# A change to a kernel

A Trainium2 kernel in raw Bass. Each change is traced through the code before it is run; then its result is given, and at the end why.

## The inputs

From the reference program:

~~~python
kernel_name = 'mk_xattn_ffn_d1_seqx_r8_2f834d'
~~~

The reference program's inputs, by name, type and shape:

~~~text
x: float32 [32, 128, 128]
ctx_1024: float32 [32, 128, 128]
L0_xattn_wq_w: float32 [16, 128, 8]
L0_xattn_wq_b: float32 [16, 8]
L0_xattn_wk_w: float32 [16, 128, 8]
L0_xattn_wk_b: float32 [16, 8]
L0_xattn_wv_w: float32 [16, 128, 8]
L0_xattn_wv_b: float32 [16, 8]
L0_xattn_wo_w: float32 [128, 128]
L0_xattn_wo_b: float32 [128]
L0_ffn_norm_w: float32 [128]
L0_ffn_w1: float32 [512, 128]
L0_ffn_w3: float32 [512, 128]
L0_ffn_w2: float32 [128, 512]
L0_ffn_gate_w: float32 [8, 128]
L0_ffn_a1: float32 [8, 16, 128]
L0_ffn_b1: float32 [8, 512, 16]
L0_ffn_a3: float32 [8, 16, 128]
L0_ffn_b3: float32 [8, 512, 16]
L0_ffn_a2: float32 [8, 16, 512]
L0_ffn_b2: float32 [8, 128, 16]
~~~

## The kernel

This version passes the check below. Parts that the changes do not touch are left out, as marked.

~~~python
from contextlib import ExitStack
import concourse.bass as bass
from concourse import mybir
F32 = mybir.dt.float32
F32R = mybir.dt.float32r
BF16 = mybir.dt.bfloat16
U32 = mybir.dt.uint32
ALU = mybir.AluOpType
ACT = mybir.ActivationFunctionType
AX_X = mybir.AxisListType.X
BATCH, SEQ, D = 32, 128, 128
HEADS, DK = 16, 8
FF, EXPERTS, RANK, TOP = 512, 8, 16, 2
ER = EXPERTS * RANK
P = 128
TILES = 4
BLK = TILES * SEQ
BLOCKS = BATCH // TILES
CHUNKS = FF // P
LN_EPS, RMS_EPS = 1e-5, 1e-6
LORA_SCALE = 32.0 / 16.0
STEPS = [(0, 0), (1, 0), (0, 1), (1, 1), (2, 0), (3, 0), (2, 1), (3, 1)]
NSTEPS = len(STEPS)
SECOND = [STEPS.index((c, 1)) for c in range(CHUNKS)]
SILU_RING = 4
AHEAD = 2
TERMS = ((0, 0), (0, 1), (1, 0))
class Signal:
    def __init__(self, sem, per_block):
        self.sem, self.per_block = sem, per_block
    def of(self, block, n=None):
        return block * self.per_block + (self.per_block if n is None else n)
def build_program(nc: bass.Bass, x, ctx_t, wq, wq_b, wkv, wkv_b, wo_t, wo_b, norm_w, gate_t, w1_t, w3_t,
                  w2_t, a1_t, a3_t, a2_t, b1, b3, b2, head_mask, identity, expert_iota, out):
    with ExitStack() as ctx:
        def sb(name, shape, dt=F32):
            return ctx.enter_context(nc.sbuf_tensor(name, shape, dt))
        def psum(name):
            return ctx.enter_context(nc.psum_tensor(name, [P, BLK], F32))
        def sem(name):
            return ctx.enter_context(nc.semaphore(name))
        def signal(name, per_block=1):
            return Signal(sem(name), per_block)
# ... lines 44 to 54 left out
        ident = sb("ident", [P, P])
# ... lines 56 to 71 left out
        w2a2 = [sb("w2a2_hi", [P, CHUNKS, D + ER], F32R), sb("w2a2_lo", [P, CHUNKS, D + ER], F32R)]
        b2_raw = sb("b2_raw", [P, D])
        b2_split = [sb("b2_hi", [P, D], F32R), sb("b2_lo", [P, D], F32R)]
# ... lines 75 to 94 left out
        x1 = [sb(f"x1_{i}", [P, TILES, D]) for i in range(3)]
# ... lines 96 to 110 left out
        w_first = [sb(f"w_first{i}", [P, TILES]) for i in range(2)]
# ... lines 112 to 114 left out
        masks = [sb(f"masks{i}", [P, TOP, BLK]) for i in range(2)]
# ... lines 116 to 118 left out
        act_first = sb("act_first", [P, CHUNKS, BLK])
        act_second = sb("act_second", [P, CHUNKS, BLK])
        scaled = sb("scaled", [P, 2, BLK])
        b_split = [sb("b_hi", [P, CHUNKS, BLK], F32R), sb("b_lo", [P, CHUNKS, BLK], F32R)]
        z_split = [sb("z_hi", [P, CHUNKS, BLK], F32R), sb("z_lo", [P, CHUNKS, BLK], F32R)]
        v_parts = sb("v_parts", [P, 2, BLK])
        v = sb("v", [P, BLK])
        v_split = [sb("v_hi", [P, BLK], F32R), sb("v_lo", [P, BLK], F32R)]
        o_t = sb("o_t", [P, BLK])
        y = sb("y", [P, TILES, D])
        h1_ps = [psum("h1_ps0"), psum("h1_ps1")]
        h3_ps = [psum("h3_ps0"), psum("h3_ps1")]
        z_ps, b_ps = psum("z_ps"), psum("b_ps")
        even_ps, odd_ps = psum("even_ps"), psum("odd_ps")
        def xn_t_bank(n):
            return h1_ps[0] if n < AHEAD else z_ps
        def kv_bank(n, half):
            return h3_ps[half] if n < AHEAD else (b_ps, z_ps)[half]
        def q_bank(n):
            return h1_ps[1] if n < AHEAD else odd_ps
        ktv_bank, o_bank = z_ps, b_ps
        heads_bank = wo_bank = logits_bank = y_bank = even_ps
        tok_bank = out_bank = odd_ps
        mask_bank, ratio_bank, u_bank = h1_ps, h1_ps[0], h3_ps
        ident_in = sem("ident_in")
        qkv_w_in = sem("qkv_w_in")
        attn_w_in = sem("attn_w_in")
        lora_w_in = sem("lora_w_in")
        hidden_w_in = sem("hidden_w_in")
        down_w_in = sem("down_w_in")
        const_pool = sem("const_pool")
        ident_bf_ready = sem("ident_bf_ready")
        wo_ready = sem("wo_ready")
        nw_ready = sem("nw_ready")
        gate_w_ready = sem("gate_w_ready")
        w_hi_ready = sem("w_hi_ready")
        w_lo_ready = sem("w_lo_ready")
        x_loaded = [signal("x_loaded0", 16), signal("x_loaded1", 16)]
        ctx_loaded = signal("ctx_loaded", 16)
        stats_done = signal("stats_done")
        mv_done = signal("mv_done")
        var_done = signal("var_done")
        rstd_done = signal("rstd_done")
        shift_done = signal("shift_done")
        xn_done = signal("xn_done")
# ... lines 164 to 200 left out
        w_first_done = signal("w_first_done")
# ... lines 202 to 214 left out
        h1_mm = signal("h1_mm", NSTEPS)
        h3_mm = signal("h3_mm", NSTEPS)
        silu_done = signal("silu_done", NSTEPS)
        act_done = signal("act_done", NSTEPS)
        mask_scaled = signal("mask_scaled")
        scaled_done = signal("scaled_done", CHUNKS - 1)
        scaled_last = signal("scaled_last")
        total_pair = signal("total_pair")
        total_done = signal("total_done", 2)
        b_hi_done = signal("b_hi_done", CHUNKS - 1)
        b_lo_pair = signal("b_lo_pair")
        b_lo_done = signal("b_lo_done", 2)
        z_hi_done = signal("z_hi_done", CHUNKS - 1)
        z_lo_pair = signal("z_lo_pair")
        z_lo_done = signal("z_lo_done", 2)
        a2z_mm = signal("a2z_mm")
        a2b_mm = signal("a2b_mm")
        v_part_done = signal("v_part_done", 2)
        v_done = signal("v_done")
        v_hi_done = signal("v_hi_done")
        v_lo_done = signal("v_lo_done")
        o_t_mm = signal("o_t_mm")
        o_t_done = signal("o_t_done")
        y_mm = signal("y_mm")
        y_done = signal("y_done")
        stored = signal("stored", 16)
        def tile4(ap):
            return ap[:].rearrange("p (t d) -> p t d", t=TILES)
        def flat(ap):
            return ap[:].rearrange("p t d -> p (t d)")
        def as_f32(ap):
            return ap.bitcast(F32)
        PARTS = (slice(0, 2), slice(2, 3), slice(3, 4))
        QKV_W_IN, ATTN_W_IN, LORA_W_IN, HIDDEN_W_IN, DOWN_W_IN = 4 * 16, 3 * 16, 5 * 16, 4 * 16, 3 * 16
        block = ctx.enter_context(nc.Block())
        @block.sync
        def _(sp):
            def load_x(n):
                if n >= 2:
                    sp.wait_ge(x1_done.sem, x1_done.of(n - 2))
                sp.dma_start(flat(x_in[n % 2]), x[:, n * BLK:(n + 1) * BLK]).then_inc(x_loaded[n % 2].sem, 16)
            def load_ctx(n):
                if n - 1 < AHEAD:
                    sp.wait_ge(kv_mm.sem, kv_mm.of(n - 1))
                else:
                    sp.wait_ge(ctx_lo_done.sem, ctx_lo_done.of(n - 1 - AHEAD))
                sp.dma_start(ctx_in[:], ctx_t[:, n * BLK:(n + 1) * BLK]).then_inc(ctx_loaded.sem, 16)
            def store(n):
                sp.wait_ge(y_done.sem, y_done.of(n))
                sp.dma_start(out[:, n * BLK:(n + 1) * BLK], flat(y)).then_inc(stored.sem, 16)
            load_x(0)
            sp.dma_start(wkv_sb[:], wkv).then_inc(qkv_w_in, 16)
            sp.dma_start(ident[:], identity).then_inc(ident_in, 16)
            sp.dma_start(wq_sb[:], wq).then_inc(qkv_w_in, 16)
            sp.dma_start(mask_sb[:], head_mask).then_inc(attn_w_in, 16)
            sp.dma_start(wo_raw[:], wo_t).then_inc(attn_w_in, 16)
            load_x(1)
            sp.dma_start(w13_raw[:, 0, :], w1_t).then_inc(hidden_w_in, 16)
            sp.dma_start(w13_raw[:, 1, :], w3_t).then_inc(hidden_w_in, 16)
            load_ctx(1)
            sp.dma_start(w2a2_raw[:, :, 0:D], w2_t.rearrange("(c p) d -> p c d", p=P)).then_inc(down_w_in, 16)
            sp.dma_start(w2a2_raw[:, :, D:D + ER], a2_t.rearrange("(c p) e -> p c e", p=P)).then_inc(down_w_in, 16)
            sp.dma_start(b2_raw[:], b2).then_inc(down_w_in, 16)
            load_x(2)
            load_ctx(2)
            for b in range(BLOCKS):
                if b + 3 < BLOCKS:
                    load_x(b + 3)
                    load_ctx(b + 3)
                if b > 0:
                    store(b - 1)
            store(BLOCKS - 1)
            sp.wait_ge(stored.sem, stored.of(BLOCKS - 1))
        @block.tensor
        def _(pe):
            def turn(dst, src):
                for t in range(TILES):
                    mm = nc.tensor.transpose(dst[:, t * P:(t + 1) * P], src(t), ident[:])
                return mm
            def by_tile(dst, stationary, moving, n=P):
                for t in range(TILES):
                    mm = nc.tensor.matmul(dst[:, t * n:(t + 1) * n], stationary(t), moving(t), start=True, stop=True)
                return mm
            def turn_x(n):
                if n >= AHEAD + 1:
                    pe.wait_ge(v_part_done.sem, v_part_done.of(n - 3, 1))
                elif n == 1:
                    pe.wait_ge(xn_t_done.sem, xn_t_done.of(0))
                pe.wait_ge(xn_done.sem, xn_done.of(n))
                turn(xn_t_bank(n), lambda t: xn[:, t, :]).then_inc(xn_t_mm.sem, 1)
            def keys_values_ahead(n, half):
                if n > 0:
                    pe.wait_ge(kv_done.sem, kv_done.of(n - 1, half + 1))
                pe.wait_ge(ctx_loaded.sem, ctx_loaded.of(n))
                for j in range(2):
                    t = 2 * half + j
                    mm = nc.tensor.matmul(kv_bank(n, half)[:, j * 2 * P:(j + 1) * 2 * P],
                                          ctx_in[:, t * SEQ:(t + 1) * SEQ], wkv_sb[:], start=True, stop=True)
                mm.then_inc(kv_mm.sem, 1)
            def keys_values(n, half):
                if half == 0:
                    pe.wait_ge(ctx_hi_done.sem, ctx_hi_done.of(n - AHEAD))
                    pe.wait_ge(ctx_lo_done.sem, ctx_lo_done.of(n - AHEAD))
                    if n >= AHEAD + 1:
                        pe.wait_ge(v_part_done.sem, v_part_done.of(n - 3))
                else:
                    pe.wait_ge(xn_t_done.sem, xn_t_done.of(n))
                for j in range(2):
                    t = 2 * half + j
                    for i, (w, m) in enumerate(TERMS):
                        mm = nc.tensor.matmul(kv_bank(n, half)[:, j * 2 * P:(j + 1) * 2 * P],
                                              ctx_split[m][:, t * SEQ:(t + 1) * SEQ], wkv_split[w][:],
                                              start=(i == 0), stop=(i == 2))
                mm.then_inc(kv_mm.sem, 1)
            def queries(n):
                if n >= AHEAD + 1:
                    pe.wait_ge(o_t_done.sem, o_t_done.of(n - 3))
                elif n == AHEAD:
                    pe.wait_ge(t_lo_done.sem, t_lo_done.of(0))
                elif n == 1:
                    pe.wait_ge(q_t_done.sem, q_t_done.of(0))
                pe.wait_ge(xn_t_done.sem, xn_t_done.of(n))
                nc.tensor.matmul(q_bank(n)[:], wq_sb[:], xn_t[:], start=True, stop=True).then_inc(q_mm.sem, 1)
            def keys_times_values(n):
                pe.wait_ge(kv_done.sem, kv_done.of(n))
                if n == 1:
                    pe.wait_ge(ktv_done.sem, ktv_done.of(0))
                by_tile(ktv_bank, lambda t: kv[:, t, 0:P], lambda t: kv[:, t, P:2 * P]).then_inc(ktv_mm.sem, 1)
            def attention_out(n):
                pe.wait_ge(q_t_done.sem, q_t_done.of(n))
                pe.wait_ge(ktv_done.sem, ktv_done.of(n))
                if n == 1:
                    pe.wait_ge(o_shifted.sem, o_shifted.of(0))
                by_tile(o_bank, lambda t: q_t[:, t * P:(t + 1) * P], lambda t: ktv[:, t, :]).then_inc(o_mm.sem, 1)
            def turn_heads(n):
                pe.wait_ge(heads_done.sem, heads_done.of(n))
                if n > 0:
                    pe.wait_ge(logits_done.sem, logits_done.of(n - 1))
                turn(heads_bank, lambda t: heads[:, t, :]).then_inc(heads_t_mm.sem, 1)
            def project(n):
                pe.wait_ge(heads_t_done.sem, heads_t_done.of(n))
                by_tile(wo_bank, lambda t: heads_t[:, t * P:(t + 1) * P], lambda t: wo_sb[:]).then_inc(wo_mm.sem, 1)
            def turn_tok(n):
                if n + 1 < BLOCKS:
                    if n >= 1:
                        pe.wait_ge(q_t_done.sem, q_t_done.of(n + 1))
                else:
                    pe.wait_ge(o_t_done.sem, o_t_done.of(n - 2))
                pe.wait_ge(tok_done.sem, tok_done.of(n))
                turn(tok_bank, lambda t: tok[:, t, :]).then_inc(tok_t_mm.sem, 1)
            def gate(n):
                if n >= 2:
                    pe.wait_ge(y_done.sem, y_done.of(n - 2))
                else:
                    pe.wait_ge(x1_done.sem, x1_done.of(n))
                pe.wait_ge(tok_t_done.sem, tok_t_done.of(n))
                by_tile(logits_bank, lambda t: tok_t[:, t * P:(t + 1) * P], lambda t: gate_sb[:], EXPERTS)\
                    .then_inc(logits_mm.sem, 1)
            def spread_masks(n):
                for k in range(TOP):
                    if n == 0:
                        pe.wait_ge((xn_t_done, q_t_done)[k].sem, (xn_t_done, q_t_done)[k].of(1))
                    else:
                        pe.wait_ge(silu_done.sem, silu_done.of(n - 1, 7 + k))
                    pe.wait_ge(spread_done.sem, spread_done.of(n, k + 1))
                    by_tile(mask_bank[k], lambda t: spread[:, k, t].rearrange("p e r -> p (e r)"),
                            lambda t: ident_bf[:]).then_inc(masks_mm.sem, 1)
            def turn_ratio(n):
                pe.wait_ge(masks_done.sem, masks_done.of(n, 1))
                pe.wait_ge(e_gap_done.sem, e_gap_done.of(n))
                turn(ratio_bank, lambda t: e_gap[:, t:t + 1].to_broadcast([P, P])).then_inc(ratio_mm.sem, 1)
            def lora_in(n, s):
                if n == 0:
                    pe.wait_ge(kv_done.sem, kv_done.of(1, s + 1))
                else:
                    pe.wait_ge(act_done.sem, act_done.of(n - 1, 7 + s))
                if s == 0:
                    pe.wait_ge(t_hi_done.sem, t_hi_done.of(n))
                    pe.wait_ge(t_lo_done.sem, t_lo_done.of(n))
                for i, (w, m) in enumerate(TERMS):
                    mm = nc.tensor.matmul(u_bank[s][:], a13[w][:, s, :], t_split[n % 2][m][:], start=(i == 0),
                                          stop=(i == 2))
                mm.then_inc(u_mm.sem, 1)
            def hidden(b, n, halves=(0, 1)):
                c, k = STEPS[n]
                cols = slice(c * P, (c + 1) * P)
                for s in halves:
# ... lines 402 to 420 left out
                    for i, (w, m) in enumerate(((0, 0), (1, 0), (0, 1))):
                        if s == 0 and n == 0 and m == 1:
                            pe.wait_ge(um_first_lo.sem, um_first_lo.of(b))
                        mm = nc.tensor.matmul(banks[n % 2][:], b13[w][:, s, cols], um[k][m][:, s, :], start=False,
                                              stop=(i == 2), skip_group_check=True)
                    mm.then_inc(done.sem, 1)
            def a2_product(b, c, k):
                if c == 0:
# ... lines 429 to 432 left out
                    else:
                        pe.wait_ge(v_part_done.sem, v_part_done.of(b - 1))
                bank, split, lo_pair, lo_done, done = ((z_ps, z_split, z_lo_pair, z_lo_done, a2z_mm),
                                                       (b_ps, b_split, b_lo_pair, b_lo_done, a2b_mm))[k]
                if c < 2:
                    pe.wait_ge(lo_pair.sem, lo_pair.of(b))
                else:
                    pe.wait_ge(lo_done.sem, lo_done.of(b, c - 1))
                for i, (w, m) in enumerate(TERMS):
                    mm = nc.tensor.matmul(bank[:], w2a2[w][:, c, D:D + ER], split[m][:, c, :],
                                          start=(c == 0 and i == 0), stop=(c == CHUNKS - 1 and i == 2),
                                          skip_group_check=True)
                if c == CHUNKS - 1:
                    mm.then_inc(done.sem, 1)
            def w2_product(b, c):
                if c == 0:
                    if b + 1 < BLOCKS:
                        pe.wait_ge(t_hi_done.sem, t_hi_done.of(b + 1))
                        pe.wait_ge(t_lo_done.sem, t_lo_done.of(b + 1))
                    else:
                        pe.wait_ge(o_t_done.sem, o_t_done.of(b - 1))
                for i, (w, m) in enumerate(TERMS):
                    nc.tensor.matmul(out_bank[:], w2a2[w][:, c, 0:D], z_split[m][:, c, :], start=(c == 0 and i == 0),
                                     stop=False, skip_group_check=True)
            def b2_product(b):
                pe.wait_ge(v_hi_done.sem, v_hi_done.of(b))
                pe.wait_ge(v_lo_done.sem, v_lo_done.of(b))
                for i, (w, m) in enumerate(TERMS):
                    mm = nc.tensor.matmul(out_bank[:], b2_split[w][:], v_split[m][:], start=False, stop=(i == 2),
                                          skip_group_check=True)
                mm.then_inc(o_t_mm.sem, 1)
            def tail(b):
                pe.wait_ge(o_t_done.sem, o_t_done.of(b))
                if b + 2 < BLOCKS:
                    pe.wait_ge(x1_done.sem, x1_done.of(b + 2))
                elif b + 1 < BLOCKS:
                    pe.wait_ge(logits_done.sem, logits_done.of(b + 1))
                else:
                    pe.wait_ge(y_done.sem, y_done.of(b - 1))
                turn(y_bank, lambda t: o_t[:, t * P:(t + 1) * P]).then_inc(y_mm.sem, 1)
            pe.wait_ge(qkv_w_in, QKV_W_IN)
            keys_values_ahead(0, 0)
            pe.wait_ge(ident_in, 16)
            turn_x(0)
            keys_values_ahead(0, 1)
# ... lines 478 to 499 left out
            for b in range(BLOCKS):
# ... lines 501 to 535 left out
                a2_product(b, 0, 1)
                a2_product(b, 0, 0)
                a2_product(b, 1, 1)
                a2_product(b, 1, 0)
                if late:
                    spread_masks(b + 1)
                w2_product(b, 0)
                w2_product(b, 1)
                if late:
                    lora_in(b + 1, 0)
                    lora_in(b + 1, 1)
                a2_product(b, 2, 1)
                a2_product(b, 2, 0)
                if late:
                    w2_product(b, 2)
                    turn_ratio(b + 1)
                a2_product(b, 3, 1)
                a2_product(b, 3, 0)
                if not late:
                    w2_product(b, 2)
                w2_product(b, 3)
            b2_product(BLOCKS - 1)
            tail(BLOCKS - 1)
        @block.scalar
        def _(sc):
            def normalise(dst, src, scale, bias, done):
                for t in range(TILES):
                    op = nc.scalar.activation(dst[:, t, :], src[:, t, :], ACT.Identity, bias=bias[:, t:t + 1],
                                              scale=scale[:, t:t + 1])
                op.then_inc(done.sem, 1)
            def normal_x(n):
                sc.wait_ge(shift_done.sem, shift_done.of(n))
                normalise(xn, x_in[n % 2], rstd, shift, xn_done)
            def x_turned(n):
                sc.wait_ge(xn_t_mm.sem, xn_t_mm.of(n))
                nc.scalar.copy(xn_t[:], xn_t_bank(n)[:]).then_inc(xn_t_done.sem, 1)
            def ctx_high(n):
                sc.wait_ge(ctx_loaded.sem, ctx_loaded.of(n))
                sc.wait_ge(kv_mm.sem, kv_mm.of(n - 1))
                nc.scalar.copy(ctx_split[0][:], ctx_in[:]).then_inc(ctx_hi_done.sem, 1)
            def queries(n):
                sc.wait_ge(q_mm.sem, q_mm.of(n))
                nc.scalar.activation(q_t[:], q_bank(n)[:], ACT.Identity, bias=bq_sb[:, 0:1]).then_inc(q_t_done.sem, 1)
            def exp_o(n):
                sc.wait_ge(o_shifted.sem, o_shifted.of(n))
                nc.scalar.activation(e_o[:], e_o[:], ACT.Exp).then_inc(o_exp.sem, 1)
            def heads_turned(n):
                sc.wait_ge(heads_t_mm.sem, heads_t_mm.of(n))
                nc.scalar.copy(heads_t[:], heads_bank[:]).then_inc(heads_t_done.sem, 1)
            def normal_tok(n):
                sc.wait_ge(shift2_done.sem, shift2_done.of(n))
                normalise(tok, x1[n % 3], rstd2, shift2, tok_done)
            def tok_turned(n):
                sc.wait_ge(tok_t_mm.sem, tok_t_mm.of(n))
                nc.scalar.copy(t_split[n % 2][0][:], tok_bank[:]).then_inc(t_hi_done.sem, 1)
                nc.scalar.copy(tok_t[:], tok_bank[:]).then_inc(tok_t_done.sem, 1)
            def exp_gap(n):
                sc.wait_ge(gap_done.sem, gap_done.of(n))
                nc.scalar.activation(e_gap[:], gap[:], ACT.Exp).then_inc(e_gap_done.sem, 1)
            def spread_onehot(n, k):
                done = (onehot_done, onehot_diff)[k]
                sc.wait_ge(done.sem, done.of(n))
                src = onehot[:, 2 * k].unsqueeze(3).to_broadcast([P, TILES, EXPERTS, RANK])
                nc.scalar.copy(spread[:, k], src).then_inc(spread_done.sem, 1)
            def mask(n, k):
                sc.wait_ge(masks_mm.sem, masks_mm.of(n, k + 1))
                if n >= 2:
                    sc.wait_ge(v_part_done.sem, v_part_done.of(n - 2, k + 1))
                nc.scalar.copy(masks[n % 2][:, k, :], mask_bank[k][:]).then_inc(masks_done.sem, 1)
            def ratio_turned(n):
                sc.wait_ge(ratio_mm.sem, ratio_mm.of(n))
                if n >= 1:
                    sc.wait_ge(scaled_done.sem, scaled_done.of(n - 1))
                    sc.wait_ge(scaled_last.sem, scaled_last.of(n - 1))
                nc.scalar.copy(ratio[:], ratio_bank[:]).then_inc(ratio_done.sem, 1)
            def um_high(n, k):
                sc.wait_ge(umf_done.sem, umf_done.of(n, 2 * k + 2))
                nc.scalar.copy(um[k][0][:], umf[k][:]).then_inc(um_hi_done.sem, 1)
            def silu_step(b, n):
                sc.wait_ge(h1_mm.sem, h1_mm.of(b, n + 1))
                nc.scalar.activation(silu[:, n % SILU_RING, :], h1_ps[n % 2][:], ACT.Silu).then_inc(silu_done.sem, 1)
            def b_high(b, part):
                sc.wait_ge(act_done.sem, act_done.of(b, SECOND[part + 1] + 1))
                nc.scalar.copy(b_split[0][:, PARTS[part], :], act_second[:, PARTS[part], :]).then_inc(b_hi_done.sem, 1)
            def z_high(b, part):
                if part == 0:
                    sc.wait_ge(total_pair.sem, total_pair.of(b))
                else:
                    sc.wait_ge(total_done.sem, total_done.of(b, part))
                nc.scalar.copy(z_split[0][:, PARTS[part], :], act_first[:, PARTS[part], :]).then_inc(z_hi_done.sem, 1)
            def v_high(b):
                sc.wait_ge(v_done.sem, v_done.of(b))
                nc.scalar.copy(v_split[0][:], v[:]).then_inc(v_hi_done.sem, 1)
            def output_t(b):
                sc.wait_ge(o_t_mm.sem, o_t_mm.of(b))
                nc.scalar.copy(o_t[:], out_bank[:]).then_inc(o_t_done.sem, 1)
            sc.dma_start(ctx_in[:], ctx_t[:, 0:BLK]).then_inc(ctx_loaded.sem, 16)
            sc.dma_start(bkv_sb[:], wkv_b.partition_broadcast(P)).then_inc(qkv_w_in, 16)
            sc.dma_start(bq_sb[:], wq_b).then_inc(qkv_w_in, 16)
# ... lines 635 to 657 left out
            sc.wait_ge(down_w_in, DOWN_W_IN)
            nc.scalar.copy(w2a2[0][:], w2a2_raw[:]).then_inc(w_hi_ready, 1)
            spread_onehot(0, 0)
            spread_onehot(0, 1)
            exp_gap(0)
            nc.scalar.activation(b2_split[0][:], b2_raw[:], ACT.Identity, scale=LORA_SCALE).then_inc(w_hi_ready, 1)
            mask(0, 0)
            mask(0, 1)
            nc.scalar.copy(wkv_split[0][:], wkv_sb[:]).then_inc(w_hi_ready, 1)
            um_high(0, 0)
            ratio_turned(0)
            um_high(0, 1)
            ctx_high(2)
            for b in range(BLOCKS):
# ... lines 672 to 695 left out
                silu_step(b, 5)
                if b + 3 < BLOCKS:
                    ctx_high(b + 3)
                silu_step(b, 6)
                silu_step(b, 7)
                b_high(b, 1)
                if late:
                    spread_onehot(b + 1, 0)
                    spread_onehot(b + 1, 1)
                b_high(b, 2)
                z_high(b, 1)
                z_high(b, 2)
                if late:
                    mask(b + 1, 0)
                    mask(b + 1, 1)
                    exp_gap(b + 1)
                if early:
                    exp_o(b + 2)
                if late:
                    um_high(b + 1, 0)
                    ratio_turned(b + 1)
                    um_high(b + 1, 1)
            v_high(BLOCKS - 1)
            output_t(BLOCKS - 1)
        @block.vector
        def _(ve):
            def moments(src, st, mean_var, st_sig, mv_sig, n):
                for t in range(TILES):
                    op = nc.vector.bn_stats(st[:, t, :], src[:, t, :])
                op.then_inc(st_sig.sem, 1)
                ve.wait_ge(st_sig.sem, st_sig.of(n))
                nc.vector.memset(carrier[:], 0.0)
                for t in range(TILES):
                    op = nc.vector.bn_aggr(mean_var[:, t, :], st[:, t, :])
                op.then_inc(mv_sig.sem, 1)
            def normalise(dst, src, mean_var, rs, rstd_sig, n, done):
                ve.wait_ge(rstd_sig.sem, rstd_sig.of(n))
                for t in range(TILES):
                    op = nc.vector.tensor_scalar(dst[:, t, :], src[:, t, :], mean_var[:, t, 0:1], rs[:, t:t + 1],
                                                 ALU.subtract, ALU.mult)
                op.then_inc(done.sem, 1)
            def moments_x(n):
                ve.wait_ge(x_loaded[n % 2].sem, x_loaded[n % 2].of(n // 2))
                if n > 0:
                    ve.wait_ge(shift_done.sem, shift_done.of(n - 1))
                moments(x_in[n % 2], stats, mv, stats_done, mv_done, n)
            def keys_values(n, half):
                ve.wait_ge(kv_mm.sem, kv_mm.of(n, half + 1))
                nc.vector.tensor_tensor(kv[:, 2 * half:2 * half + 2, :],
                                        kv_bank(n, half)[:].rearrange("p (t d) -> p t d", t=2),
                                        bkv_sb[:].unsqueeze(1).to_broadcast([P, 2, 2 * P]), ALU.add)\
                    .then_inc(kv_done.sem, 1)
            def mask_ktv(n):
                ve.wait_ge(ktv_mm.sem, ktv_mm.of(n))
                nc.vector.tensor_tensor(ktv[:], tile4(ktv_bank), mask_sb[:].unsqueeze(1).to_broadcast([P, TILES, P]),
                                        ALU.mult).then_inc(ktv_done.sem, 1)
            def shift_o(n):
                ve.wait_ge(o_mm.sem, o_mm.of(n))
                o = o_bank[:].rearrange("p (g k) -> p g k", k=DK)
                nc.vector.tensor_reduce(top_o[:], o, AX_X, ALU.max).then_inc(top_o_done.sem, 1)
                ve.wait_ge(top_o_done.sem, top_o_done.of(n))
                if n > 0:
                    ve.wait_ge(heads_done.sem, heads_done.of(n - 1))
                nc.vector.tensor_tensor(e_o[:], o, top_o[:].unsqueeze(2).to_broadcast([P, TILES * HEADS, DK]),
                                        ALU.subtract).then_inc(o_shifted.sem, 1)
            def sum_exp(n):
                ve.wait_ge(o_exp.sem, o_exp.of(n))
                nc.vector.tensor_reduce(sum_o[:], e_o[:], AX_X, ALU.add).then_inc(sum_o_done.sem, 1)
                ve.wait_ge(sum_o_done.sem, sum_o_done.of(n))
                nc.vector.reciprocal(rec_o[:], sum_o[:]).then_inc(rec_o_done.sem, 1)
            def residual(n):
                ve.wait_ge(wo_mm.sem, wo_mm.of(n))
                nc.vector.tensor_tensor(x1[n % 3][:], tile4(wo_bank), x_in[n % 2][:], ALU.add).then_inc(x1_done.sem, 1)
            def moments_x1(n):
                ve.wait_ge(x1_done.sem, x1_done.of(n))
                moments(x1[n % 3], stats2, mv2, stats2_done, mv2_done, n)
            def tok_low(n):
                ve.wait_ge(t_hi_done.sem, t_hi_done.of(n))
                ve.wait_ge(tok_t_done.sem, tok_t_done.of(n))
                nc.vector.tensor_tensor(t_split[n % 2][1][:], tok_bank[:], as_f32(t_split[n % 2][0][:]), ALU.subtract)\
                    .then_inc(t_lo_done.sem, 1)
            def top_logits(n):
                ve.wait_ge(logits_mm.sem, logits_mm.of(n))
                nc.vector.tensor_copy(flat(logits), logits_bank[:, 0:TILES * EXPERTS]).then_inc(logits_done.sem, 1)
                ve.wait_ge(logits_done.sem, logits_done.of(n))
                nc.vector.memset(carrier[:], 0.0)
                for t in range(TILES):
                    op = nc.vector.max(top_l[:, t, :], logits[:, t, :])
                op.then_inc(top_l_done.sem, 1)
                ve.wait_ge(top_l_done.sem, top_l_done.of(n))
                nc.vector.tensor_tensor(gap[:], top_l[:, :, 1], top_l[:, :, 0], ALU.subtract).then_inc(gap_done.sem, 1)
            def onehots(n):
                for t in range(TILES):
                    op = nc.vector.max_index(top_i[:, t, :], top_l[:, t, :], logits[:, t, :])
                op.then_inc(top_i_done.sem, 1)
                ve.wait_ge(top_i_done.sem, top_i_done.of(n))
                for k in range(TOP):
                    op = nc.vector.tensor_tensor(onehot[:, k], iota_sb[:].unsqueeze(1).to_broadcast([P, TILES, EXPERTS]),
                                                 top_i[:, :, k:k + 1].to_broadcast([P, TILES, EXPERTS]), ALU.is_equal)
                op.then_inc(onehot_done.sem, 1)
                ve.wait_ge(onehot_done.sem, onehot_done.of(n))
                nc.vector.tensor_tensor(onehot[:, 2], onehot[:, 1], onehot[:, 0], ALU.subtract)\
                    .then_inc(onehot_diff.sem, 1)
            def first_weight(n):
                ve.wait_ge(e_gap_done.sem, e_gap_done.of(n))
                nc.vector.tensor_scalar(den[:], e_gap[:], 1.0, None, ALU.add).then_inc(den_done.sem, 1)
                ve.wait_ge(den_done.sem, den_done.of(n))
                nc.vector.reciprocal(w_first[n % 2][:], den[:]).then_inc(w_first_done.sem, 1)
            def mask_u(n, k):
                if n > 0 and k == 1:
                    ve.wait_ge(um_diff_lo.sem, um_diff_lo.of(n - 1))
                ve.wait_ge(masks_done.sem, masks_done.of(n, k + 1))
                for s in range(2):
                    ve.wait_ge(u_mm.sem, u_mm.of(n, s + 1))
                    nc.vector.tensor_tensor(umf[k][:, s, :], u_bank[s][:], masks[n % 2][:, k, :], ALU.mult)\
                        .then_inc(umf_done.sem, 1)
            def um_low(n):
                ve.wait_ge(um_hi_done.sem, um_hi_done.of(n, 1))
                nc.vector.tensor_tensor(um[0][1][:], umf[0][:], as_f32(um[0][0][:]), ALU.subtract)\
                    .then_inc(um_first_lo.sem, 1)
            def act_step(b, n):
                c, k = STEPS[n]
                if b > 0 and k == 0 and c < 2:
                    ve.wait_ge(z_lo_pair.sem, z_lo_pair.of(b - 1))
                if b > 0 and k == 1 and c < 2:
                    ve.wait_ge(b_lo_pair.sem, b_lo_pair.of(b - 1))
                if b > 0 and k == 1 and c == 2:
                    ve.wait_ge(scaled_done.sem, scaled_done.of(b - 1))
                ve.wait_ge(silu_done.sem, silu_done.of(b, n + 1))
                ve.wait_ge(h3_mm.sem, h3_mm.of(b, n + 1))
                nc.vector.tensor_tensor((act_first, act_second)[k][:, c, :], silu[:, n % SILU_RING, :],
                                        h3_ps[n % 2][:], ALU.mult).then_inc(act_done.sem, 1)
            def scale_last(b):
                ve.wait_ge(total_pair.sem, total_pair.of(b))
                ve.wait_ge(act_done.sem, act_done.of(b))
                nc.vector.tensor_tensor(scaled[:, 1, :], act_second[:, 3, :], ratio[:], ALU.mult)\
                    .then_inc(scaled_last.sem, 1)
            def total(b, c):
                if c == 2:
                    ve.wait_ge(scaled_done.sem, scaled_done.of(b))
                else:
                    ve.wait_ge(scaled_last.sem, scaled_last.of(b))
                nc.vector.tensor_tensor(act_first[:, c, :], act_first[:, c, :], scaled[:, c - 2, :], ALU.add)\
                    .then_inc(total_done.sem, 1)
            def b_low(b, part):
                ve.wait_ge(b_hi_done.sem, b_hi_done.of(b, part + 1))
                nc.vector.tensor_tensor(b_split[1][:, PARTS[part], :], act_second[:, PARTS[part], :],
                                        as_f32(b_split[0][:, PARTS[part], :]), ALU.subtract).then_inc(b_lo_done.sem, 1)
            def z_low(b, part):
                ve.wait_ge(z_hi_done.sem, z_hi_done.of(b, part + 1))
                nc.vector.tensor_tensor(z_split[1][:, PARTS[part], :], act_first[:, PARTS[part], :],
                                        as_f32(z_split[0][:, PARTS[part], :]), ALU.subtract).then_inc(z_lo_done.sem, 1)
            def v_part(b, k):
                done = (a2z_mm, a2b_mm)[k]
                ve.wait_ge(done.sem, done.of(b))
                if k == 1:
                    ve.wait_ge(mask_scaled.sem, mask_scaled.of(b))
                elif b > 0:
                    ve.wait_ge(v_done.sem, v_done.of(b - 1))
                nc.vector.tensor_tensor(v_parts[:, k, :], (z_ps, b_ps)[k][:], masks[b % 2][:, k, :], ALU.mult)\
                    .then_inc(v_part_done.sem, 1)
            def v_sum(b):
                ve.wait_ge(v_part_done.sem, v_part_done.of(b))
                nc.vector.tensor_tensor(v[:], v_parts[:, 0, :], v_parts[:, 1, :], ALU.add).then_inc(v_done.sem, 1)
            def v_low(b):
                ve.wait_ge(v_hi_done.sem, v_hi_done.of(b))
                nc.vector.tensor_tensor(v_split[1][:], v[:], as_f32(v_split[0][:]), ALU.subtract)\
                    .then_inc(v_lo_done.sem, 1)
            def finish(b):
                ve.wait_ge(y_mm.sem, y_mm.of(b))
                ve.wait_ge(w_first_done.sem, w_first_done.of(b))
                if b > 0:
                    ve.wait_ge(stored.sem, stored.of(b - 1))
                for t in range(TILES):
                    op = nc.vector.scalar_tensor_tensor(out=y[:, t, :], in0=y_bank[:, t * P:(t + 1) * P],
                                                        scalar=w_first[b % 2][:, t:t + 1], in1=x1[b % 3][:, t, :],
                                                        op0=ALU.mult, op1=ALU.add)
                op.then_inc(y_done.sem, 1)
            def low(i, split, raw, scale):
                ve.wait_ge(w_hi_ready, i + 1)
                if scale is None:
                    op = nc.vector.tensor_tensor(split[1][:], raw[:], as_f32(split[0][:]), ALU.subtract)
                else:
                    op = nc.vector.scalar_tensor_tensor(out=split[1][:], in0=raw[:], scalar=scale,
                                                        in1=as_f32(split[0][:]), op0=ALU.mult, op1=ALU.subtract)
                op.then_inc(w_lo_ready, 1)
            moments_x(0)
            ve.wait_ge(ident_in, 16)
            nc.vector.tensor_copy(ident_bf[:], ident[:]).then_inc(ident_bf_ready, 1)
            normalise(xn, x_in[0], mv, rstd, rstd_done, 0, xn_done)
            ve.wait_ge(qkv_w_in, QKV_W_IN)
# ... lines 887 to 891 left out
            nc.vector.scalar_tensor_tensor(out=wo_sb[:], in0=bo_sb[:], scalar=1.0 / HEADS, in1=wo_raw[:],
                                           op0=ALU.mult, op1=ALU.add).then_inc(wo_ready, 1)
            ve.wait_ge(xn_t_mm.sem, xn_t_mm.of(0))
            normalise(xn, x_in[1], mv, rstd, rstd_done, 1, xn_done)
            shift_o(0)
            ve.wait_ge(lora_w_in, LORA_W_IN)
            nc.vector.tensor_scalar(nw_sb[:], nw_raw[:], (1.0 + RMS_EPS) ** -0.5, None, ALU.mult).then_inc(nw_ready, 1)
            sum_exp(0)
            keys_values(1, 0)
            keys_values(1, 1)
            ve.wait_ge(nw_ready, 1)
            nc.vector.tensor_scalar(gate_sb[:], gate_raw[:], nw_sb[:, 0:1], None, ALU.mult).then_inc(gate_w_ready, 1)
            residual(0)
            moments_x1(0)
# ... lines 906 to 923 left out
            for b in range(BLOCKS):
# ... lines 925 to 948 left out
                if early:
                    shift_o(b + 2)
                if late:
                    onehots(b + 1)
                act_step(b, 6)
                act_step(b, 7)
                scale_last(b)
                total(b, 2)
                total(b, 3)
                b_low(b, 1)
                b_low(b, 2)
                z_low(b, 1)
                z_low(b, 2)
                if late:
                    mask_u(b + 1, 0)
                if early:
                    sum_exp(b + 2)
                if late:
                    um_low(b + 1)
                    mask_u(b + 1, 1)
                    first_weight(b + 1)
                v_part(b, 0)
                v_part(b, 1)
            v_sum(BLOCKS - 1)
            v_low(BLOCKS - 1)
            finish(BLOCKS - 1)
        @block.gpsimd
        def _(pool):
            def inverse_root(mean_var, var_out, neg, rs, sh, var_sig, rstd_sig, shift_sig, n, eps):
                nc.gpsimd.tensor_tensor(neg[:], mean_var[:, :, 0], minus_one[:], ALU.mult)
                nc.gpsimd.tensor_tensor(var_out[:], mean_var[:, :, 1], eps[:], ALU.add).then_inc(var_sig.sem, 1)
                pool.wait_ge(var_sig.sem, var_sig.of(n))
                nc.gpsimd.tensor_tensor(rs[:], var_out[:], minus_half[:], ALU.pow).then_inc(rstd_sig.sem, 1)
                pool.wait_ge(rstd_sig.sem, rstd_sig.of(n))
                nc.gpsimd.tensor_tensor(sh[:], neg[:], rs[:], ALU.mult).then_inc(shift_sig.sem, 1)
            def rstd_x(n):
                pool.wait_ge(mv_done.sem, mv_done.of(n))
                if n > 0:
                    pool.wait_ge(xn_done.sem, xn_done.of(n - 1))
                inverse_root(mv, var_eps, neg_mean, rstd, shift, var_done, rstd_done, shift_done, n, eps_ln)
            def rstd_x1(n):
                pool.wait_ge(mv2_done.sem, mv2_done.of(n))
                if n > 0:
                    pool.wait_ge(tok_done.sem, tok_done.of(n - 1))
                inverse_root(mv2, var_eps2, neg_mean2, rstd2, shift2, var2_done, rstd2_done, shift2_done, n, eps_rms)
            def ctx_low(n):
                pool.wait_ge(ctx_hi_done.sem, ctx_hi_done.of(n - AHEAD))
                nc.gpsimd.tensor_tensor(ctx_split[1][:], ctx_in[:], as_f32(ctx_split[0][:]), ALU.subtract)\
                    .then_inc(ctx_lo_done.sem, 1)
            def norm_heads(n):
                pool.wait_ge(rec_o_done.sem, rec_o_done.of(n))
                nc.gpsimd.tensor_tensor(heads[:].rearrange("p t (h k) -> p (t h) k", k=DK), e_o[:],
                                        rec_o[:].unsqueeze(2).to_broadcast([P, TILES * HEADS, DK]), ALU.mult)\
                    .then_inc(heads_done.sem, 1)
            def um_low(n):
                pool.wait_ge(um_hi_done.sem, um_hi_done.of(n))
                nc.gpsimd.tensor_tensor(um[1][1][:], umf[1][:], as_f32(um[1][0][:]), ALU.subtract)\
                    .then_inc(um_diff_lo.sem, 1)
            def scale_mask(b):
                pool.wait_ge(umf_done.sem, umf_done.of(b))
                pool.wait_ge(ratio_done.sem, ratio_done.of(b))
                nc.gpsimd.tensor_tensor(masks[b % 2][:, 1, :], masks[b % 2][:, 1, :], ratio[:], ALU.mult)\
                    .then_inc(mask_scaled.sem, 1)
            def v_sum(b):
                pool.wait_ge(v_part_done.sem, v_part_done.of(b))
                nc.gpsimd.tensor_tensor(v[:], v_parts[:, 0, :], v_parts[:, 1, :], ALU.add).then_inc(v_done.sem, 1)
            def v_low(b):
                pool.wait_ge(v_hi_done.sem, v_hi_done.of(b))
                nc.gpsimd.tensor_tensor(v_split[1][:], v[:], as_f32(v_split[0][:]), ALU.subtract)\
                    .then_inc(v_lo_done.sem, 1)
            def scale_step(b, c):
                if c == 0 and b > 0:
                    pool.wait_ge(total_done.sem, total_done.of(b - 1))
                pool.wait_ge(act_done.sem, act_done.of(b, SECOND[c] + 1))
                nc.gpsimd.tensor_tensor(scaled[:, c % 2, :], act_second[:, c, :], ratio[:], ALU.mult)\
                    .then_inc(scaled_done.sem, 1)
            def total_first(b):
                pool.wait_ge(scaled_done.sem, scaled_done.of(b, 2))
                nc.gpsimd.tensor_tensor(act_first[:, 0:2, :], act_first[:, 0:2, :], scaled[:], ALU.add)\
                    .then_inc(total_pair.sem, 1)
            def b_low(b):
                pool.wait_ge(b_hi_done.sem, b_hi_done.of(b, 1))
                nc.gpsimd.tensor_tensor(b_split[1][:, PARTS[0], :], act_second[:, PARTS[0], :],
                                        as_f32(b_split[0][:, PARTS[0], :]), ALU.subtract).then_inc(b_lo_pair.sem, 1)
            def z_low(b):
                pool.wait_ge(z_hi_done.sem, z_hi_done.of(b, 1))
                nc.gpsimd.tensor_tensor(z_split[1][:, PARTS[0], :], act_first[:, PARTS[0], :],
                                        as_f32(z_split[0][:, PARTS[0], :]), ALU.subtract).then_inc(z_lo_pair.sem, 1)
            nc.gpsimd.memset(eps_ln[:], LN_EPS)
            nc.gpsimd.memset(eps_rms[:], LN_EPS * RMS_EPS / (1.0 + RMS_EPS))
# ... lines 1039 to 1070 left out
_OUT = "out_dram"
def kernel(**inputs):
# ... lines 1073 to 1077 left out
    def heads_side_by_side(w):
        return w.transpose(1, 0, 2).reshape(D, HEADS * DK)
# ... lines 1080 to 1101 left out
    for name, value in arrays.items():
        value = np.ascontiguousarray(value)
        feed[f"in_{name}_dram"] = value
        args.append(nc.dram_tensor(f"in_{name}_dram", value.shape, mybir.dt.from_np(value.dtype), kind="ExternalInput").ap())
    args.append(nc.dram_tensor(_OUT, (SEQ, BATCH * D), F32, kind="ExternalOutput").ap())
# ... lines 1107 to 1110 left out
~~~

## The check

Each version is built for the chip and then run in the instruction-level simulator with its race detector on. The run must end, and the outputs must be finite and agree with the reference within bounds. A version can fail by a data race, a semaphore race, a deadlock, NaN or inf, wrong values, a read of memory that it has not written, or a refusal by the build. The simulator fills memory that was never written with NaN and refuses most reads of bytes that still belong to an earlier tile. The race detector takes semaphore waits and drains, with what follows from them, as order. Queue order serves between TensorE's matmuls and transposes, except in the row-tile case below; on another engine it does not order a compute instruction's write after an earlier compute instruction's read, whatever the distance. It also counts as data races, when nothing orders them, two engines on one PSUM bank and 32-partition quadrant, reads included; two matmuls from different row tiles of one tiling mode into one bank and quadrant; and two Pool instructions in which different Q7 cores both read or both write the same 16 partitions, the cores being counted from each operand's start partition. A wait on an engine's compute instruction covers its earlier compute instructions. Most reads of SBUF or PSUM bytes last written under another tensor's name are refused, padding included.

## Change 1, to the kernel above

~~~diff
--- before.py
+++ after.py
@@ -139,6 +139,7 @@
         ktv_bank, o_bank = z_ps, b_ps
         heads_bank = wo_bank = logits_bank = y_bank = even_ps
         tok_bank = out_bank = odd_ps
+        last_out, last_turned = (odd_ps, h1_ps[0]), (even_ps, h3_ps[0])
         mask_bank, ratio_bank, u_bank = h1_ps, h1_ps[0], h3_ps
         ident_in = sem("ident_in")
         qkv_w_in = sem("qkv_w_in")
@@ -238,6 +239,15 @@
         y_mm = signal("y_mm")
         y_done = signal("y_done")
         stored = signal("stored", 16)
+        last_v_part = sem("last_v_part")
+        last_v = sem("last_v")
+        last_v_hi = sem("last_v_hi")
+        last_v_lo = sem("last_v_lo")
+        last_o_t_mm = sem("last_o_t_mm")
+        last_o_t = sem("last_o_t")
+        last_y_mm = sem("last_y_mm")
+        last_y = sem("last_y")
+        last_stored = sem("last_stored")
         def tile4(ap):
             return ap[:].rearrange("p (t d) -> p t d", t=TILES)
         def flat(ap):
@@ -245,6 +255,10 @@
         def as_f32(ap):
             return ap.bitcast(F32)
         PARTS = (slice(0, 2), slice(2, 3), slice(3, 4))
+        LAST = BLOCKS - 1
+        HALF = BLK // 2
+        def half(i):
+            return slice(i * HALF, (i + 1) * HALF)
         QKV_W_IN, ATTN_W_IN, LORA_W_IN, HIDDEN_W_IN, DOWN_W_IN = 4 * 16, 3 * 16, 5 * 16, 4 * 16, 3 * 16
         block = ctx.enter_context(nc.Block())
         @block.sync
@@ -283,8 +297,12 @@
                     load_ctx(b + 3)
                 if b > 0:
                     store(b - 1)
-            store(BLOCKS - 1)
-            sp.wait_ge(stored.sem, stored.of(BLOCKS - 1))
+            for i in range(2):
+                sp.wait_ge(last_y, i + 1)
+                sp.dma_start(out[:, LAST * BLK + i * HALF:LAST * BLK + (i + 1) * HALF], flat(y)[:, half(i)])\
+                    .then_inc(last_stored, 16)
+            sp.wait_ge(stored.sem, stored.of(LAST - 1))
+            sp.wait_ge(last_stored, 32)
         @block.tensor
         def _(pe):
             def turn(dst, src):
@@ -452,8 +470,13 @@
                     else:
                         pe.wait_ge(o_t_done.sem, o_t_done.of(b - 1))
                 for i, (w, m) in enumerate(TERMS):
-                    nc.tensor.matmul(out_bank[:], w2a2[w][:, c, 0:D], z_split[m][:, c, :], start=(c == 0 and i == 0),
-                                     stop=False, skip_group_check=True)
+                    if b < LAST:
+                        nc.tensor.matmul(out_bank[:], w2a2[w][:, c, 0:D], z_split[m][:, c, :],
+                                         start=(c == 0 and i == 0), stop=False, skip_group_check=True)
+                        continue
+                    for h in range(2):
+                        nc.tensor.matmul(last_out[h][:, 0:HALF], w2a2[w][:, c, 0:D], z_split[m][:, c, half(h)],
+                                         start=(c == 0 and i == 0), stop=False, skip_group_check=True)
             def b2_product(b):
                 pe.wait_ge(v_hi_done.sem, v_hi_done.of(b))
                 pe.wait_ge(v_lo_done.sem, v_lo_done.of(b))
@@ -554,8 +577,19 @@
                 if not late:
                     w2_product(b, 2)
                 w2_product(b, 3)
-            b2_product(BLOCKS - 1)
-            tail(BLOCKS - 1)
+            for i in range(2):
+                pe.wait_ge(last_v_hi, i + 1)
+                pe.wait_ge(last_v_lo, i + 1)
+                for j, (w, m) in enumerate(TERMS):
+                    mm = nc.tensor.matmul(last_out[i][:, 0:HALF], b2_split[w][:], v_split[m][:, half(i)], start=False,
+                                          stop=(j == 2), skip_group_check=True)
+                mm.then_inc(last_o_t_mm, 1)
+            pe.wait_ge(y_done.sem, y_done.of(LAST - 1))
+            for i in range(2):
+                pe.wait_ge(last_o_t, i + 1)
+                for t in (2 * i, 2 * i + 1):
+                    mm = nc.tensor.transpose(last_turned[i][:, t * P:(t + 1) * P], o_t[:, t * P:(t + 1) * P], ident[:])
+                mm.then_inc(last_y_mm, 1)
         @block.scalar
         def _(sc):
             def normalise(dst, src, scale, bias, done):
@@ -715,8 +749,12 @@
                     um_high(b + 1, 0)
                     ratio_turned(b + 1)
                     um_high(b + 1, 1)
-            v_high(BLOCKS - 1)
-            output_t(BLOCKS - 1)
+            for i in range(2):
+                sc.wait_ge(last_v, i + 1)
+                nc.scalar.copy(v_split[0][:, half(i)], v[:, half(i)]).then_inc(last_v_hi, 1)
+            for i in range(2):
+                sc.wait_ge(last_o_t_mm, i + 1)
+                nc.scalar.copy(o_t[:, half(i)], last_out[i][:, 0:HALF]).then_inc(last_o_t, 1)
         @block.vector
         def _(ve):
             def moments(src, st, mean_var, st_sig, mv_sig, n):
@@ -854,13 +892,6 @@
                     ve.wait_ge(v_done.sem, v_done.of(b - 1))
                 nc.vector.tensor_tensor(v_parts[:, k, :], (z_ps, b_ps)[k][:], masks[b % 2][:, k, :], ALU.mult)\
                     .then_inc(v_part_done.sem, 1)
-            def v_sum(b):
-                ve.wait_ge(v_part_done.sem, v_part_done.of(b))
-                nc.vector.tensor_tensor(v[:], v_parts[:, 0, :], v_parts[:, 1, :], ALU.add).then_inc(v_done.sem, 1)
-            def v_low(b):
-                ve.wait_ge(v_hi_done.sem, v_hi_done.of(b))
-                nc.vector.tensor_tensor(v_split[1][:], v[:], as_f32(v_split[0][:]), ALU.subtract)\
-                    .then_inc(v_lo_done.sem, 1)
             def finish(b):
                 ve.wait_ge(y_mm.sem, y_mm.of(b))
                 ve.wait_ge(w_first_done.sem, w_first_done.of(b))
@@ -967,11 +998,34 @@
                     um_low(b + 1)
                     mask_u(b + 1, 1)
                     first_weight(b + 1)
-                v_part(b, 0)
-                v_part(b, 1)
-            v_sum(BLOCKS - 1)
-            v_low(BLOCKS - 1)
-            finish(BLOCKS - 1)
+                if late:
+                    v_part(b, 0)
+                    v_part(b, 1)
+            ve.wait_ge(a2z_mm.sem, a2z_mm.of(LAST))
+            ve.wait_ge(a2b_mm.sem, a2b_mm.of(LAST))
+            ve.wait_ge(mask_scaled.sem, mask_scaled.of(LAST))
+            ve.wait_ge(v_done.sem, v_done.of(LAST - 1))
+            for i in range(2):
+                for k in range(2):
+                    op = nc.vector.tensor_tensor(v_parts[:, k, half(i)], (z_ps, b_ps)[k][:, half(i)],
+                                                 masks[LAST % 2][:, k, half(i)], ALU.mult)
+                op.then_inc(last_v_part, 1)
+                ve.wait_ge(last_v_part, i + 1)
+                nc.vector.tensor_tensor(v[:, half(i)], v_parts[:, 0, half(i)], v_parts[:, 1, half(i)], ALU.add)\
+                    .then_inc(last_v, 1)
+            for i in range(2):
+                ve.wait_ge(last_v_hi, i + 1)
+                nc.vector.tensor_tensor(v_split[1][:, half(i)], v[:, half(i)], as_f32(v_split[0][:, half(i)]),
+                                        ALU.subtract).then_inc(last_v_lo, 1)
+            ve.wait_ge(w_first_done.sem, w_first_done.of(LAST))
+            ve.wait_ge(stored.sem, stored.of(LAST - 1))
+            for i in range(2):
+                ve.wait_ge(last_y_mm, i + 1)
+                for t in (2 * i, 2 * i + 1):
+                    op = nc.vector.scalar_tensor_tensor(out=y[:, t, :], in0=last_turned[i][:, t * P:(t + 1) * P],
+                                                        scalar=w_first[LAST % 2][:, t:t + 1],
+                                                        in1=x1[LAST % 3][:, t, :], op0=ALU.mult, op1=ALU.add)
+                op.then_inc(last_y, 1)
         @block.gpsimd
         def _(pool):
             def inverse_root(mean_var, var_out, neg, rs, sh, var_sig, rstd_sig, shift_sig, n, eps):
~~~

### Trace

1. The diff, hunk by hunk.
- `last_out = (odd_ps, h1_ps[0])` and `last_turned = (even_ps, h3_ps[0])` alias four existing banks.
- Nine plain semaphores `last_*` are added.
- `LAST = 7`, `HALF = 256` and `half(i)` are added.
- sync: the last store becomes two DMAs of 256 columns on `last_stored`, then waits for `stored.of(6)` and 32.
- tensor, `w2_product`: for block 7 each product becomes two 256-column matmuls, one in `odd_ps`, one in `h1_ps[0]`.
- tensor, end: `b2_product(7)` and `tail(7)` become halves.
- scalar: `v_high(7)` and `output_t(7)` become halves.
- vector: `v_sum` and `v_low` are removed; `v_part` runs under `late`; block 7's tail is in halves.

2. Semaphore counts. `last_v_part`, `last_v`, `last_v_hi`, `last_v_lo`, `last_o_t_mm`, `last_o_t`, `last_y_mm` and `last_y` each get 1 then 2, from one engine, with waits `i + 1`. `last_stored` gets 16 + 16 and is only waited at 32, so the two DMAs in flight cannot confuse a partial count. Counts close.

3. Cycle check of the tail. Vector computes v half 0 then half 1, needing, after the four waits ahead of the loop, only `last_v_part` from itself. Scalar then fills both high halves, vector both low halves, PE waits hi and lo 1, then 2. Scalar copies `o_t` on `last_o_t_mm`, PE transposes on `last_o_t`, vector finishes on `last_y_mm`. No backward arrow. The PE wait `y_done.of(6)` needs `finish(6)`, whose call site is left out; vector's final section has no finish(6), so it belongs to the loop. No deadlock appears.

4. Were old signals of block 7 still needed? `v_part_done.of(7)`, `v_done.of(7)`, `o_t_done.of(7)` and `y_done.of(7)` were used by the removed tail. Printed waits reach `v_part_done.of(b - 1)` and `o_t_done.of(b - 1)` at most, so 6. `late` is set in left-out lines; its uses with `b + 1` fit b < 7. Closed as far as the print shows.

5. SBUF reuse on vector. `v_parts` was read by pool's `v_sum(6)`: `v_done.of(6)` covers it. `v` was read by scalar's `v_high(6)` and pool's `v_low(6)`; `b2_product(6)` waits for both `v_hi_done` and `v_lo_done`. Its call is left out, but it shares `odd_ps` with `w2_product(7, 0)`, which waits for `o_t_done.of(6)`, so it lies before. The later `a2b_mm.of(7)` wait then covers those reads. Closed.

6. `v_split` and `o_t`. Scalar writes `v_split[0]` after `last_v`, and vector had waited `a2b_mm.of(7)`, behind PE's reads for block 6. Vector's low half follows too. `o_t` halves are written after `last_o_t_mm`, which PE raises behind `tail(6)` in its queue (`y_done.of(6)` must exist). `y` is rewritten after `stored.of(6)`; the store of half 0 and the writes of half 1 are disjoint. Closed.

7. `even_ps` and `h3_ps[0]`. The transposes into `even_ps` follow `y_done.of(6)`. Does anything still read `h3_ps[0]`? Its last reader is `act_step(7, 6)` on vector, before the `last_v` increments; those lead through scalar's `last_v_hi` to PE. Closed. Reader and writer of the two halves sit in different banks, so scalar's copy of `odd_ps` does not meet PE's matmul into `h1_ps[0]`.

8. Accumulation. For c = 0, i = 0 both h matmuls have `start=True`, each in its own bank; c = 1, 2, 3 and b2 add with start False on columns 0:256. Twelve plus three terms per half, `has_written` set on those columns. 256 fp32 columns are 1 KiB, within one bank. Values close: half 1 takes v columns 256:512 and transposes t = 2, 3 from `o_t`.

9. `h1_ps[0]` at the first write. Who read it last? STEPS index 6 is even, so `hidden(7, 6)` fills it and scalar reads it:
`nc.scalar.activation(silu[:, n % SILU_RING, :], h1_ps[n % 2][:], ACT.Silu).then_inc(silu_done.sem, 1)`
with n = 6, raising `silu_done` to 7*8 + 7 = 63. PE's new write in `w2_product(7, 0)` must follow 63.
In blocks 0 to 6 the next user of that bank is `spread_masks(b + 1)`, with `pe.wait_ge(silu_done.sem, silu_done.of(n - 1, 7 + k))`: k = 0 waits for exactly this read. In block 7 `late` is false and this wait is skipped.

10. Do the waits that remain on PE imply 63? `w2_product(7, 0)` itself waits only for `o_t_done.of(6)`, before the output of block 7. The `a2_product` calls for c = 0 and 1 wait for `lo_pair.of(7)`. `b_lo_pair` and `z_lo_pair` come from pool after `b_hi_done.of(7, 1)` and `z_hi_done.of(7, 1)`. The scalar calls `b_high(b, 0)` and `z_high(b, 0)` are not among the lines from `silu_step(b, 5)` on, so they are earlier in the queue than step 6. `total_pair` needs `scaled_done.of(b, 2)`, so `act_done` of SECOND[1] + 1 = 4, steps 0 to 3. None of these reaches step 6. The first wait that surely does is `lo_done.of(b, c - 1)` in `a2_product(7, 2, 1)`, as `b_low(b, 1)` follows `act_step(7, 6)` on vector; it is issued after `w2_product(7, 0)` and `(7, 1)`.

11. Could a left-out line supply the order? Reusing banks for `hidden(7, 7)` needs step 5's reads of the odd banks, not step 6's. Pool's loop order is left out: if `scale_step(b, 2)`, which waits for act_done 7, ran ahead of `z_low(b)`, then `z_lo_pair` would carry silu step 6 along. The printed lines do not show that; `z_low` becomes ready earlier, its high part preceding silu step 5. That stays open.

12. Without that accident, the scalar read and PE write of `h1_ps[0]` are unordered. The PSUM page of the Trainium skill has two engines on one bank and quadrant colliding, with no arbitration, and asks for a semaphore guard by bank. Several matmuls between them are distance, not order.

13. Weighing. Tail counts, SBUF reuse and values close. The open access is the `start=True` matmul on `last_out[1]` in block 7, whose guard lived only in the skipped `spread_masks`. The forecast is a data race between `silu_step(7, 6)` and `w2_product(7, 0)`, with the left-out pool order as the chief chance of a pass.

Verdict before the run: it fails with a data race (chance of passing: 36 in 100).

### Result

The version failed with a data race.

~~~text
PsumBankConflict: PSUM bank conflict (core 0): PE WRITE(h1_ps0) and the earlier Activation READ(h1_ps0) both use PSUM bank 0, partitions 0-31, and nothing orders them: the earlier instruction is Activation instruction #308 and engine PE is only synchronized with Activation instructions through #307.
Prior Instruction I-2611 : ACT Activation wait:S[h1_mm]>=63 out=[dt.float32@silu_set+1024:[[2048, 128], [1, 512]]] in=[dt.float32@h1_ps0_set:[[512, 128], [1, 512]], 0, 1, 0] func=ActivationFunctionType.Silu  update:S[silu_done]++1
Current Instruction I-1965 :  PE Matmult out=[dt.float32@h1_ps0_set:[[512, 128], [1, 256]]] in=[dt.float32r@z_hi_set+256:[[2048, 128], [1, 256]], dt.float32r@w2a2_hi_set:[[1024, 128], [1, 128]]] start_tensor_calc=True stop_tensor_calc=False tile_size=(128, 128) tile_position=(0, 0) 
~~~

## Trying a fix

Steps 9 to 12 found this fault. Activation #308, waiting for `h1_mm` 63, is `silu_step(7, 6)`; the PE matmult on `h1_ps0` is half 1 of `w2_product(7, 0)`. PE is synchronized only through #307, so it needs `silu_done` at 63.

~~~diff
--- before.py
+++ after.py
@@ -470,4 +470,5 @@
                     else:
                         pe.wait_ge(o_t_done.sem, o_t_done.of(b - 1))
+                        pe.wait_ge(silu_done.sem, silu_done.of(b, 7))
                 for i, (w, m) in enumerate(TERMS):
                     if b < LAST:
~~~

The new wait for 7 * 8 + 7 = 63 puts the last scalar read of `h1_ps[0]` before the first `start=True` write there. A deadlock would need `hidden(7, 6)` behind this wait on PE, but it likely lies in the left-out lines before the products. `h3_ps[0]` and `even_ps` have their own order through `last_v_hi` and `y_done`. A second fault resting on left-out lines is the remaining risk, and a small one. Chance of passing: 90 in 100.

The patched version passed the check.

The run confirms that the wait for 63 cures the race and adds no deadlock, in the simulator; the patched version was not run on a chip. The forecast's place for `hidden(7, 6)` is a guess at left-out lines, and the pass agrees with it. Half 0 in `odd_ps` does not need this wait, yet stands behind it.

## Why change 1 failed

The PSUM page of the Trainium skill decides the case: two engines on one bank and quadrant need a semaphore order, and PE queue order does not cover another engine's read. Before the change, block 7's `w2_product` wrote only `odd_ps`, guarded by `o_t_done`; in earlier blocks the wait in `spread_masks` guards `h1_ps[0]`.

A chip has no protection either. The skill states that such a collision is not arbitrated, raises an error and corrupts reads.

The trace in hindsight. The forecast was right, by the true cause; steps 9 and 10 decided it.

Step 4 is false in "Printed waits reach `v_part_done.of(b - 1)` and `o_t_done.of(b - 1)` at most": pool's `v_sum` waits for `v_part_done.of(b)` and PE's `tail` for `o_t_done.of(b)`. Their loop calls are left out.

Step 9's "`late` is false" and step 11's readiness of `z_low` rested on left-out lines. The first result settles step 11's doubt: the pool order does not carry silu step 6 to PE. The patched version passed, and no second fault showed.

To carry over. When a last-iteration path moves a product into a PSUM bank used by another stage, check that its first write there is ordered, by a wait or by what a wait implies, after the last use of that bank by another engine. A guard may live in a next-iteration call that the last trip skips.
